# A change to a kernel

A Trainium2 kernel in Tile for eight cores. Each change is traced through the code before it is run; then its result is given, and at the end why.

## The inputs

From the reference program:

~~~python
kernel_name = 'mk_flamingo_gated_d2_seqx_r8_1dc51c'
~~~

The reference program's inputs, by name, type and shape, before any split over the cores:

~~~text
x: bfloat16 [4, 256, 128]
ctx_1024: bfloat16 [4, 256, 128]
g_xattn: bfloat16 [2]
g_ffn: bfloat16 [2]
L0_xattn_Wq: bfloat16 [128, 128]
L0_xattn_Wk: bfloat16 [128, 128]
L0_xattn_Wv: bfloat16 [128, 128]
L0_xattn_gru_wih: bfloat16 [384, 128]
L0_xattn_gru_whh: bfloat16 [384, 128]
L0_xattn_gru_bih: bfloat16 [384]
L0_xattn_gru_bhh: bfloat16 [384]
L0_xattn_slot_norm_w: bfloat16 [128]
L0_xattn_input_norm_w: bfloat16 [128]
L0_ffn_gate_w: bfloat16 [8, 128]
L0_ffn_We: bfloat16 [8, 128, 128]
L1_xattn_Wq: bfloat16 [128, 64]
L1_xattn_bq: bfloat16 [64]
L1_xattn_Wk: bfloat16 [128, 64]
L1_xattn_bk: bfloat16 [64]
L1_xattn_Wv: bfloat16 [128, 64]
L1_xattn_bv: bfloat16 [64]
L1_xattn_Wo: bfloat16 [1024, 128]
L1_xattn_bo: bfloat16 [128]
L1_ffn_W1: bfloat16 [8, 128, 512]
L1_ffn_b1: bfloat16 [8, 512]
L1_ffn_W2: bfloat16 [8, 512, 128]
L1_ffn_b2: bfloat16 [8, 128]
L1_ffn_Wr: bfloat16 [128, 8]
L1_ffn_br: bfloat16 [8]
~~~

## The kernel

This version passes the check below.

~~~python
import concourse.bass as bass
from concourse import mybir
from concourse.masks import make_identity
F32 = mybir.dt.float32
BF = mybir.dt.bfloat16
ALU = mybir.AluOpType
AF = mybir.ActivationFunctionType
AX = mybir.AxisListType
def input_shard_spec():
    return {
        "x": (("core_a", "core_b"), None, None),
        "ctx_1024": (("core_a", "core_b"), None, None),
    }
def bf16_of(v):
    import ml_dtypes
    return float(ml_dtypes.bfloat16(v))
def kernel(tc, ins, outs):
    nc = tc.nc
    V, S, G, PE, SY = nc.vector, nc.scalar, nc.gpsimd, nc.tensor, nc.sync
    out = outs[0]
    with tc.sbuf_pool(name="sb", bufs=1) as sb, tc.psum_pool(name="ps", bufs=1) as ps:
        cnt = [0]
        def T(shape, dt=F32, name=None):
            cnt[0] += 1
            return sb.tile(shape, dt, name=name or f"t{cnt[0]}")
        def P(tag, shape=(128, 512), dt=F32):
            cnt[0] += 1
            return ps.tile(list(shape), dt, tag=tag, name=f"p{cnt[0]}")
        def row(name):
            return ins[name].rearrange("(o d) -> o d", o=1)
        def col(name):
            return ins[name].rearrange("(d o) -> d o", o=1)
        with tc.manual_schedule():
            xs = T([128, 2, 128], BF, "xs")
            cs = T([128, 2, 128], BF, "cs")
            wk = T([128, 128], BF, "wk")
            wq = T([128, 128], BF, "wq")
            wv = T([128, 128], BF, "wv")
            wih = T([128, 3, 128], BF, "wih")
            whh = T([128, 3, 128], BF, "whh")
            swb = T([128, 2], BF, "swb")
            bn = T([128, 128], BF, "bn")
            gt = T([128, 4], BF, "gt")
            gw = T([8, 128], BF, "gw")
            we = T([128, 8, 128], BF, "we")
            wq1 = T([128, 64], BF, "wq1")
            wk1 = T([128, 64], BF, "wk1")
            wv1 = T([128, 64], BF, "wv1")
            bqkv = T([64, 3], BF, "bqkv")
            wo = T([128, 8, 128], BF, "wo")
            bo0 = T([128, 128], BF, "bo0")
            wr = T([128, 8], BF, "wr")
            br0 = T([128, 8], BF, "br0")
            b14 = T([128, 8, 128], BF, "b14")
            b2r = T([128, 8, 128], BF, "b2r")
            w1 = T([128, 8, 512], BF, "w1")
            w2 = T([128, 8, 4, 128], BF, "w2")
            zt = T([128, 256], BF, "zt")
            def warm(n, bank):
                p = P(bank, (128, 256))
                for _ in range(n):
                    PE.matmul(p[:], lhsT=zt[:, 0:128], rhs=zt[:], start=True, stop=True)
            dum = T([128, 1], F32, "dum")
            dum2 = T([128, 1], F32, "dum2")
            ident = T([128, 128], BF, "ident")
            identf = T([128, 128], F32, "identf")
            mh = T([128, 4], F32, "mh")
            eps2 = T([128, 128], BF, "eps2")
            half0 = T([128, 128], BF, "half0")
            one0 = T([128, 128], BF, "one0")
            ones2 = T([128, 2], BF, "ones2")
            ghb = T([128, 384], BF, "ghb")
            blk = T([128, 4, 128], BF, "blk")
            ehi = bf16_of(1e-6)
            SY.dma_start(out=xs[:], in_=ins["x"][0].rearrange("(p t) d -> p t d", t=2))
            S.dma_start(out=cs[:], in_=ins["ctx_1024"][0].rearrange("(p t) d -> p t d", t=2))
            V.memset(zt[:], 0.0)
            V.memset(ident[:], 1.0)
            V.memset(dum[:], 0.0)
            V.memset(mh[:], -0.5)
            warm(1, "s0")
            halft = PE.snap((PE.partition_id() % 2) * 128)
            warm(6, "s0")
            halfv = V.snap(V.partition_id() % 2)
            G.affine_select(out=ident[:], in_=ident[:], compare_op=ALU.is_equal, fill=0.0, base=0, pattern=[[-1, 128]], channel_multiplier=1)
            SY.dma_start(out=wk[:], in_=ins["L0_xattn_Wk"][:, :])
            S.dma_start(out=wq[:], in_=ins["L0_xattn_Wq"][:, :])
            SY.dma_start(out=swb[:, 1:2], in_=col("L0_xattn_input_norm_w"))
            S.dma_start(out=wv[:], in_=ins["L0_xattn_Wv"][:, :])
            G.dma_start(out=swb[:, 0:1], in_=col("L0_xattn_slot_norm_w"))
            SY.dma_start(out=wih[:], in_=ins["L0_xattn_gru_wih"].rearrange("(t p) d -> p t d", p=128))
            G.dma_start(out=whh[:], in_=ins["L0_xattn_gru_whh"].rearrange("(t p) d -> p t d", p=128))
            S.activation(dum2[:], dum[:], AF.Exp)
            V.memset(ghb[:], 0.0)
            V.memset(eps2[:], 0.0)
            V.memset(half0[:], 0.0)
            V.memset(eps2[0:1, :], ehi)
            V.memset(eps2[32:33, :], 1e-6 - ehi)
            V.memset(half0[0:1, :], 0.5)
            V.memset(half0[32:33, :], 0.5)
            SY.dma_start(out=ghb[0:1, 0:256], in_=row("L0_xattn_gru_bih")[:, 0:256])
            SY.dma_start(out=ghb[32:33, :], in_=row("L0_xattn_gru_bhh"))
            SY.dma_start(out=bn[:], in_=row("L0_xattn_gru_bih")[:, 256:384].broadcast_to([128, 128]))
            SY.dma_start(out=gt[:, 0:2], in_=row("g_xattn").broadcast_to([128, 2]))
            SY.dma_start(out=gt[:, 2:4], in_=row("g_ffn").broadcast_to([128, 2]))
            SY.dma_start(out=we[:], in_=ins["L0_ffn_We"].rearrange("e d m -> d e m"))
            SY.dma_start(out=gw[:], in_=ins["L0_ffn_gate_w"][:, :])
            for i, (w, b) in enumerate((("q", wq1), ("k", wk1), ("v", wv1))):
                SY.dma_start(out=b[:], in_=ins["L1_xattn_W" + w][:, :])
                SY.dma_start(out=bqkv[:, i : i + 1], in_=col("L1_xattn_b" + w))
            SY.dma_start(out=wo[:], in_=ins["L1_xattn_Wo"].rearrange("(j p) d -> p j d", p=128))
            SY.dma_start(out=wr[:], in_=ins["L1_ffn_Wr"][:, :])
            def rpow(o, i):
                n = i.shape[1]
                G.tensor_tensor(o, i, mh[:, 0:n], op=ALU.pow)
            st = T([128, 2, 6], F32, "st")
            mv = T([128, 2, 2], F32, "mv")
            junk = T([128, 256], F32, "junk")
            pv = T([128, 6], F32, "pv")
            pr = T([128, 6], F32, "pr")
            xc = T([128, 2, 128], BF, "xc")
            xcT = T([128, 256], BF, "xcT")
            ctxT = T([128, 256], BF, "ctxT")
            swf = T([128, 2], F32, "swf")
            m1 = T([128, 128], BF, "m1")
            g = T([128, 256], BF, "g")
            ctxw = T([128, 256], BF, "ctxw")
            wvT = T([128, 128], BF, "wvT")
            vcT = T([128, 256], BF, "vcT")
            wihT = T([128, 384], BF, "wihT")
            vp = T([128, 2, 384], BF, "vp")
            whhT = T([128, 384], BF, "whhT")
            dr = T([128, 2, 128], BF, "dr")
            th = T([128, 4], F32, "th")
            thh = T([128, 2], F32, "thh")
            H = T([128, 2, 128], F32, "H0")
            HT = T([128, 256], BF, "HT0")
            hh = T([128, 128], F32, "hh")
            V.tensor_copy(identf[:], ident[:])
            for t in range(2):
                V.bn_stats(st[:, t, :], xs[:, t, :])
            pc = P("t0", (128, 2, 128), BF)
            for t in range(2):
                PE.transpose(pc[:, t, :], cs[:, t, :], ident[:])
            for t in range(2):
                V.bn_aggr(mv[:, t, :], st[:, t, :])
            def ttr_c(t):
                V.tensor_tensor_reduce(out=junk[:, t * 128 : t * 128 + 128], in0=cs[:, t, :], in1=cs[:, t, :], scale=1 / 128, scalar=1e-6, op0=ALU.mult, op1=ALU.add, accum_out=pv[:, 4 + t : 5 + t])
            V.tensor_scalar(xc[:, 0, :], xs[:, 0, :], mv[:, 0, 0:1], None, op0=ALU.subtract)
            V.tensor_scalar(pv[:, 0:2], mv[:, :, 1], 1.0 + 1e-6, 1e-11, op0=ALU.mult, op1=ALU.add)
            V.tensor_scalar(pv[:, 2:4], mv[:, :, 1], 0.25, 0.25e-5, op0=ALU.mult, op1=ALU.add)
            G.memset(ones2[:], 1.0)
            rpow(pr[:, 0:4], pv[:, 0:4])
            V.tensor_scalar(xc[:, 1, :], xs[:, 1, :], mv[:, 1, 0:1], None, op0=ALU.subtract)
            V.tensor_copy(swf[:, 1:2], swb[:, 1:2])
            ttr_c(0)
            V.tensor_scalar(ctxw[:], pc[:].rearrange("p a b -> p (a b)"), swf[:, 1:2], None, op0=ALU.mult)
            ttr_c(1)
            rpow(pr[:, 4:6], pv[:, 4:6])
            warm(2, "s0")
            pm = P("a0", (128, 128))
            PE.matmul(pm[:], lhsT=wk[:], rhs=wq[:], start=True, stop=True)
            S.copy(m1[:], pm[:])
            px = P("t1", (128, 2, 128), BF)
            for t in range(2):
                PE.transpose(px[:, t, :], xc[:, t, :], ident[:])
            S.copy(ctxT[:], pc[:].rearrange("p a b -> p (a b)"))
            V.tensor_copy(xcT[:], px[:].rearrange("p a b -> p (a b)"))
            V.tensor_scalar(swf[:, 0:1], swb[:, 0:1], 128.0 ** -0.5, None, op0=ALU.mult)
            warm(2, "s0")
            pg = []
            for mt in range(2):
                p = P(("a1", "s1")[mt], (128, 128))
                PE.matmul(p[:], lhsT=m1[:], rhs=ctxw[:, mt * 128 : mt * 128 + 128], start=True, stop=True)
                pg.append(p)
            pwv = P("g0", (128, 128), BF)
            PE.transpose(pwv[:], wv[:], ident[:])
            S.activation(g[:, 0:128], pg[0][:], AF.Copy, scale=swf[:, 0:1])
            S.copy(wvT[:], pwv[:])
            V.tensor_scalar(g[:, 128:256], pg[1][:], swf[:, 0:1], None, op0=ALU.mult)
            def row_bcast(rs):
                rp = P("t0", (128, 256))
                for t in range(2):
                    PE.transpose(rp[:, t * 128 : t * 128 + 128], rs[:, t : t + 1].to_broadcast([128, 128]), identf[:])
                return rp
            def scores(HT, halves):
                sp = [P(f"s{i}", (128, 256)) for i in range(2)]
                if halves:
                    for k in range(2):
                        for mt in range(2):
                            PE.matmul(sp[mt][:, k * 128 : k * 128 + 128], lhsT=g[:, mt * 128 : mt * 128 + 128], rhs=HT[:, k * 128 : k * 128 + 128], start=True, stop=True)
                else:
                    for mt in range(2):
                        PE.matmul(sp[mt][:], lhsT=g[:, mt * 128 : mt * 128 + 128], rhs=HT[:], start=True, stop=True)
                return sp
            rp = row_bcast(pr)
            rbc = T([128, 256], F32, "rbc0")
            S.copy(rbc[:], rp[:])
            for t in range(2):
                V.tensor_scalar(dr[:, t, :], ident[:], pr[:, 2 + t : 3 + t], None, op0=ALU.mult)
            sp = scores(xcT, False)
            pvc = P("g1", (128, 256))
            PE.matmul(pvc[:], lhsT=wvT[:], rhs=ctxw[:], start=True, stop=True)
            ph = P("t1", (128, 2, 128))
            for t in range(2):
                PE.matmul(ph[:, t, :], lhsT=xc[:, t, :], rhs=dr[:, t, :], start=True, stop=True)
            pw = P("a0", (128, 3, 128), BF)
            for t in range(3):
                PE.transpose(pw[:, t, :], wih[:, t, :], ident[:])
            S.copy(vcT[:], pvc[:])
            S.copy(wihT[:, 256:384], pw[:, 2, :])
            S.copy(HT[:], ph[:].rearrange("p a b -> p (a b)"))
            pwh = P("g0", (128, 3, 128), BF)
            for t in range(3):
                PE.transpose(pwh[:, t, :], whh[:, t, :], ident[:])
            for t in range(2):
                G.tensor_scalar(H[:, t, :], xc[:, t, :], pr[:, 2 + t : 3 + t], 0.0, op0=ALU.mult, op1=ALU.add)
            G.tensor_scalar(hh[:], H[:, 0, :], 0.5, 0.0, op0=ALU.mult, op1=ALU.add)
            G.memset(one0[:], 0.0)
            G.memset(one0[0:1, :], 1.0)
            G.memset(bo0[:], 0.0)
            G.memset(br0[:], 0.0)
            G.memset(b2r[:], 0.0)
            G.memset(b14[:], 0.0)
            SY.dma_start(out=bo0[0:1, :], in_=row("L1_xattn_bo"))
            SY.dma_start(out=br0[0:1, :], in_=row("L1_ffn_br"))
            SY.dma_start(out=b14[0:4, :, :], in_=ins["L1_ffn_b1"].rearrange("e (c h) -> c e h", c=4))
            SY.dma_start(out=b2r[0:1, :, :], in_=ins["L1_ffn_b2"].rearrange("(o e) d -> o e d", o=1))
            SY.dma_start(out=w1[:], in_=ins["L1_ffn_W1"].rearrange("e d h -> d e h"))
            SY.dma_start(out=w2[:], in_=ins["L1_ffn_W2"].rearrange("e (c p) d -> p e c d", p=128))
            W = {}
            def late_pre():
                cen = T([128, 128], BF, "cen")
                V.tensor_scalar(cen[:], ident[:], -1.0 / 128, None, op0=ALU.add)
                W["cen"] = cen
            def late_small():
                gs = T([8, 1])
                V.tensor_reduce(gs[:], gw[:], axis=AX.X, op=ALU.add)
                ident2 = T([128, 64], BF, "ident2")
                V.tensor_tensor(ident2[:], ident[:, 0:64], ident[:, 64:128], op=ALU.add)
                V.tensor_scalar(gs[:], gs[:], 1.0 / 128, None, op0=ALU.mult)
                bf32 = T([64, 3])
                V.tensor_copy(bf32[:], bqkv[:])
                bqb = T([64, 128], BF, "bqb")
                V.tensor_scalar(bqb[:], bqkv[:, 0:1].to_broadcast([64, 128]), 0.125, None, op0=ALU.mult)
                W["ident2"], W["gs"], W["bf32"], W["bqb"] = ident2, gs, bf32, bqb
            def late_small2():
                gwc = T([8, 128])
                V.tensor_scalar(gwc[:], gw[:], W["gs"][:, 0:1], None, op0=ALU.subtract)
                W["gwc"] = gwc
                V.tensor_scalar(thh[:, 0:1], th[:, 0:1], 0.25, None, op0=ALU.mult)
                V.tensor_scalar(thh[:, 1:2], th[:, 0:1], -0.5, None, op0=ALU.mult)
            wec = T([128, 8, 128], BF, "wec")
            wecf = wec[:].rearrange("p e m -> p (e m)")
            W["wecf"] = wecf
            def late_g0():
                wef = we[:].rearrange("p e m -> p (e m)")
                W["pe"] = [P(f"a{i}") for i in range(2)]
                for i in range(2):
                    if i == 1:
                        yield
                    PE.matmul(W["pe"][i][:], lhsT=W["cen"][:], rhs=wef[:, i * 512 : i * 512 + 512], start=True, stop=True)
            def late_e0():
                V.tensor_copy(wecf[:, 0:512], W["pe"][0][:])
                S.copy(wecf[:, 512:1024], W["pe"][1][:])
            def late_g1():
                pk = P("a0")
                for i, w in enumerate((wk1, wv1)):
                    PE.matmul(pk[0:64, i * 256 : i * 256 + 256], lhsT=w[:], rhs=ctxT[:], start=True, stop=True)
                yield
                po = P("a1")
                PE.matmul(po[:, 0:8], lhsT=W["gwc"][:], rhs=identf[0:8, 0:8], start=True, stop=True)
                PE.matmul(po[0:64, 256:384], lhsT=wq1[:], rhs=ident[:], start=True, stop=True)
                for j in range(8):
                    PE.matmul(po[0:64, 128:256], lhsT=W["ident2"][:], rhs=wo[:, j, :], start=j == 0, stop=j == 7)
                W["pk"], W["po"] = pk, po
            kT = T([64, 256], BF, "kT")
            vT = T([64, 256], BF, "vT")
            gwT = T([128, 8], F32, "gwT")
            wos = T([64, 128], BF, "wos")
            wqT = T([64, 128], BF, "wqT")
            ak = T([128, 256], BF, "ak")
            bqk = T([128, 256], F32, "bqk")
            v1 = T([128, 2, 128], BF, "v1")
            def late_e1():
                pk, po = W["pk"], W["po"]
                for i, dst in ((0, kT), (1, vT)):
                    S.activation(dst[:], pk[0:64, i * 256 : i * 256 + 256], AF.Identity, bias=W["bf32"][:, i + 1 : i + 2])
                qs = T([64, 1])
                V.tensor_reduce(qs[:], po[0:64, 256:384], axis=AX.X, op=ALU.add)
                V.tensor_copy(gwT[:], po[:, 0:8])
                V.tensor_scalar(qs[:], qs[:], 1.0 / 128, None, op0=ALU.mult)
                V.tensor_copy(wos[:], po[0:64, 128:256])
                V.tensor_scalar(wqT[:], po[0:64, 256:384], qs[:, 0:1], 0.125, op0=ALU.subtract, op1=ALU.mult)
            def late_g2():
                pa = P("a0", (128, 2, 256))
                PE.matmul(pa[:, 0, :], lhsT=wqT[:], rhs=kT[:], start=True, stop=True)
                PE.matmul(pa[:, 1, :], lhsT=W["bqb"][:], rhs=kT[:], start=True, stop=True)
                yield
                pb = P("a1", (128, 2, 128))
                for t in range(2):
                    PE.matmul(pb[:, t, :], lhsT=one0[:], rhs=bo0[:], start=True, stop=False)
                    PE.matmul(pb[:, t, :], lhsT=vT[:, t * 128 : t * 128 + 128], rhs=wos[:], start=False, stop=True)
                W["pa"], W["pb"] = pa, pb
            def late_e2():
                S.copy(ak[:], W["pa"][:, 0, :])
                S.copy(bqk[:], W["pa"][:, 1, :])
                S.copy(v1[:], W["pb"][:])
            x1 = T([128, 128], F32, "x1")
            xown = T([128, 128], F32, "xown")
            hx = T([128, 128], F32, "hx")
            rs = None
            for it in range(3):
                last = it == 2
                tiles = [0] if last else [0, 1]
                nt = len(tiles)
                if it > 0:
                    ss = T([128, 2], F32, f"ss{it}")
                    rs = T([128, 2], F32, f"rs{it}")
                    for t in range(2):
                        V.tensor_tensor_reduce(out=junk[:, t * 128 : t * 128 + 128], in0=H[:, t, :], in1=H[:, t, :], scale=1 / 128, scalar=4e-6, op0=ALU.mult, op1=ALU.add, accum_out=ss[:, t : t + 1])
                    rpow(rs[:], ss[:])
                    if not last:
                        G.tensor_scalar(hh[:], H[:, 0, :], 0.5, 0.0, op0=ALU.mult, op1=ALU.add)
                    HT = T([128, 256], BF, f"HT{it}")
                    for t in range(2):
                        p = P(f"t{t}", (128, 128))
                        PE.transpose(p[:], H[:, t, :], identf[:])
                        S.copy(HT[:, t * 128 : t * 128 + 128], p[:])
                    scp = scores(HT, True)
                    sp = [T([128, 256], F32, f"sp{it}{i}") for i in range(2)]
                    for i in range(2):
                        S.copy(sp[i][:], scp[i][:])
                    if it == 1:
                        S.activation(th[:], gt[:], AF.Tanh)
                        late_e0()
                        late_small()
                    else:
                        Hown = T([128, 128], F32, "Hown")
                        V.tensor_copy(Hown[:], H[:, bass.ds(halfv, 1), :].rearrange("p a b -> p (a b)"))
                        V.tensor_copy(xown[:], xs[:, bass.ds(halfv, 1), :].rearrange("p a b -> p (a b)"))
                        V.tensor_scalar(hx[:], Hown[:], thh[:, 0:1], None, op0=ALU.mult)
                        late_e1()
                    warm(3, "g0")
                    rbc = row_bcast(rs)
                def own(ap, t):
                    return ap[:, bass.ds(halft, 128)] if last else ap[:, t * 128 : t * 128 + 128]
                ssb = T([128, 2, 256], F32, f"ssb{it}")
                E = T([128, 2, 256], BF, f"E{it}")
                sm = T([128, 2], F32, f"sm{it}")
                rb = T([128, 2], BF, f"rb{it}")
                mx = T([128, 2], F32, f"mx{it}")
                nmx = T([128, 2], F32, f"nmx{it}")
                v2 = T([128, 2, 384], BF, f"v2{it}")
                for mt in range(2):
                    V.tensor_tensor_reduce(out=ssb[:, mt, :], in0=sp[mt][:], in1=rbc[:], scale=pr[:, 4 + mt : 5 + mt], scalar=-3.0e38, op0=ALU.mult, op1=ALU.max, accum_out=mx[:, mt : mt + 1])
                    if it == 0 and mt == 0:
                        V.tensor_scalar(wihT[:, 0:256], pw[:, 0:2, :].rearrange("p a b -> p (a b)"), 0.5, None, op0=ALU.mult)
                    V.tensor_scalar(nmx[:, mt : mt + 1], mx[:, mt : mt + 1], -1.0, None, op0=ALU.mult)
                    S.activation(E[:, mt, :], ssb[:, mt, :], AF.Exp, bias=nmx[:, mt : mt + 1], accum_out=sm[:, mt : mt + 1])
                if it == 0:
                    V.tensor_scalar(whhT[:], pwh[:].rearrange("p a b -> p (a b)"), 0.25, None, op0=ALU.mult)
                    pvp = []
                    for t in range(2):
                        p = P(f"s{t}", (128, 384))
                        PE.matmul(p[:], lhsT=vcT[:, t * 128 : t * 128 + 128], rhs=wihT[:], start=True, stop=True)
                        pvp.append(p)
                ghp = []
                for t in tiles:
                    p = P(f"a{t}", (128, 384))
                    PE.matmul(p[:], lhsT=half0[:], rhs=ghb[:], start=True, stop=False)
                    ghp.append(p)
                for t in tiles:
                    PE.matmul(ghp[t][:], lhsT=own(HT, t), rhs=whhT[:], start=False, stop=True)
                gxp = [P(f"g{t}", (128, 256)) for t in tiles]
                den = P("t0", (128, 2))
                PE.matmul(den[:], lhsT=eps2[:], rhs=ones2[:], start=True, stop=False)
                if it > 0:
                    warm(5 if it == 1 else 7, "s1")
                ghz = T([128, 2, 256], BF, f"ghz{it}")
                ghn = T([128, 2, 128], F32, f"ghn{it}")
                for t in tiles:
                    S.copy(ghz[:, t, :], ghp[t][:, 0:256])
                for t in tiles:
                    S.copy(ghn[:, t, :], ghp[t][:, 256:384])
                rd = T([128, 2], F32, f"rd{it}")
                dd = T([128, 2, 128], BF, f"dd{it}")
                def dens(mt):
                    for t in tiles:
                        PE.matmul(den[:, t : t + 1], lhsT=own(E[:, mt, :], t), rhs=rb[:, mt : mt + 1], start=False, stop=mt == 1 and t == tiles[-1])
                gxn = {}
                def gxn_mm(t):
                    gxn[t] = P(("t1", "t0")[t], (128, 128))
                    PE.matmul(gxn[t][:], lhsT=dd[:, t, :], rhs=bn[:], start=True, stop=False)
                    for mt in range(2):
                        PE.matmul(gxn[t][:], lhsT=own(E[:, mt, :], t), rhs=v2[:, mt, 256:384], start=False, stop=False)
                rbf = T([128, 2], F32, f"rbf{it}")
                for mt in range(2):
                    if it == 0:
                        V.reciprocal(rbf[:, mt : mt + 1], sm[:, mt : mt + 1])
                    with nc.allow_low_precision(reason="bf16 matmul operand"):
                        V.reciprocal(rb[:, mt : mt + 1], sm[:, mt : mt + 1])
                    if it == 0:
                        V.tensor_scalar(v2[:, mt, 0:256], pvp[mt][:, 0:256], pr[:, 4 + mt : 5 + mt], rbf[:, mt : mt + 1], op0=ALU.mult, op1=ALU.mult)
                    else:
                        V.tensor_scalar(v2[:, mt, :], vp[:, mt, :], rb[:, mt : mt + 1], None, op0=ALU.mult)
                dens(0)
                dens(1)
                for t in tiles:
                    V.tensor_scalar(dd[:, t, :], ident[:], den[:, t : t + 1], None, op0=ALU.mult)
                    if t == 0:
                        V.reciprocal(rd[:, 0:nt], den[:, 0:nt])
                    PE.matmul(gxp[t][:], lhsT=own(E[:, 0, :], t), rhs=v2[:, 0, 0:256], start=True, stop=False)
                for t in tiles:
                    PE.matmul(gxp[t][:], lhsT=own(E[:, 1, :], t), rhs=v2[:, 1, 0:256], start=False, stop=False)
                    PE.matmul(gxp[t][:], lhsT=dd[:, t, :], rhs=ghz[:, t, :], start=False, stop=True)
                if it == 0:
                    for mt in range(2):
                        V.tensor_scalar(v2[:, mt, 256:384], pvp[mt][:, 256:384], pr[:, 4 + mt : 5 + mt], rbf[:, mt : mt + 1], op0=ALU.mult, op1=ALU.mult)
                for t in tiles:
                    gxn_mm(t)
                if it == 0:
                    late_pre()
                if it == 1:
                    late_small2()
                late = (late_g0, late_g1, late_g2)[it]()
                next(late)
                tz = T([128, 2, 256], F32, f"tz{it}")
                zH = T([128, 2, 128], F32, f"zH{it}")
                zz = T([128, 2, 128], F32, f"zz{it}")
                nn = T([128, 2, 128], F32, f"nn{it}")
                tt = T([128, 2, 128], BF, f"tt{it}")
                mm = T([128, 2, 128], F32, f"mm{it}")
                for k in range(2):
                    for t in tiles:
                        sl = slice(k * 128, k * 128 + 128)
                        S.activation(tz[:, t, sl], gxp[t][:, sl], AF.Tanh, scale=rd[:, t : t + 1])
                for t in tiles:
                    V.scalar_tensor_tensor(tt[:, t, :], tz[:, t, 0:128], 1.0, ghn[:, t, :], op0=ALU.add, op1=ALU.mult)
                for t in tiles:
                    PE.matmul(gxn[t][:], lhsT=dd[:, t, :], rhs=tt[:, t, :], start=False, stop=True)
                    S.activation(nn[:, t, :], gxn[t][:], AF.Tanh, scale=rd[:, t : t + 1])
                for _ in late:
                    pass
                warm((0, 2, 3)[it], "s1")
                if it == 0:
                    for t in range(2):
                        S.activation(vp[:, t, :], pvp[t][:], AF.Copy, scale=pr[:, 4 + t : 5 + t])
                    G.memset(blk[:], 1.0)
                    G.affine_select(out=blk[:], in_=blk[:], compare_op=ALU.is_equal, fill=0.0, base=0, pattern=[[-1, 4], [0, 128]], channel_multiplier=1)
                if last:
                    late_e2()
                    V.scalar_tensor_tensor(zz[:, 0, :], tz[:, 0, 128:256], 1.0, hx[:], op0=ALU.add, op1=ALU.mult)
                    V.tensor_tensor(zH[:, 0, :], zz[:, 0, :], xown[:], op=ALU.add)
                    V.scalar_tensor_tensor(mm[:, 0, :], tz[:, 0, 128:256], 1.0, nn[:, 0, :], op0=ALU.subtract, op1=ALU.mult)
                    V.scalar_tensor_tensor(x1[:], mm[:, 0, :], thh[:, 1:2], zH[:, 0, :], op0=ALU.mult, op1=ALU.add)
                else:
                    G.tensor_scalar(zz[:, 1, :], tz[:, 1, 128:256], 0.5, 0.5, op0=ALU.mult, op1=ALU.add)
                    G.tensor_tensor(zH[:, 1, :], zz[:, 1, :], H[:, 1, :], op=ALU.mult)
                    V.scalar_tensor_tensor(zH[:, 0, :], tz[:, 0, 128:256], 1.0, hh[:], op0=ALU.add, op1=ALU.mult)
                    Hn = T([128, 2, 128], F32, f"H{it + 1}")
                    for t in tiles:
                        V.scalar_tensor_tensor(mm[:, t, :], tz[:, t, 128:256], 1.0, nn[:, t, :], op0=ALU.subtract, op1=ALU.mult)
                    for t in tiles:
                        V.tensor_tensor(Hn[:, t, :], zH[:, t, :], mm[:, t, :], op=ALU.subtract)
                    H = Hn
            stx = T([128, 9], F32, "stx")
            ec = T([128, 1], F32, "ec")
            G.memset(ec[:], 2.718281828459045)
            G.memset(stx[:, 6:8], 0.0)
            G.memset(stx[:, 8:9], 128e-5)
            blkf = blk[:].rearrange("p c t -> p (c t)")
            def stats(x, name):
                mv = T([128, 2], F32, name + "m")
                r = T([128, 1], F32, name + "r")
                V.bn_stats(stx[:, 0:6], x[:])
                V.bn_aggr(mv[:], stx[:])
                rpow(r[:], mv[:, 1:2])
                return mv[:, 0:1], r
            p = P("t0", (128, 128))
            PE.transpose(p[:], x1[:], identf[:])
            _, r1 = stats(x1, "l1")
            warm(2, "s1")
            x1Tf = T([128, 128], F32, "x1Tf")
            S.copy(x1Tf[:], p[:])
            x1Tb = T([128, 128], BF, "x1Tb")
            S.copy(x1Tb[:], p[:])
            lgp = P("t1", (128, 8))
            PE.matmul(lgp[:], lhsT=x1Tf[:], rhs=gwT[:], start=True, stop=True)
            yp = []
            cuts = ((0, 256, "g0"), (256, 640, "g1"), (640, 1024, "s0"))
            for a, b, tag in cuts:
                p = P(tag)
                PE.matmul(p[:, 0 : b - a], lhsT=x1Tb[:], rhs=wecf[:, a:b], start=True, stop=True)
                yp.append(p)
            ys = T([128, 8, 128], BF, "ys")
            ysf = ys[:].rearrange("p e m -> p (e m)")
            m8 = T([128, 8], F32, "m8")
            d0 = T([128, 8], F32, "d0")
            e0 = T([128, 8], F32, "e0")
            me = T([128, 8], F32, "me")
            sw0 = T([128, 1], F32, "sw0")
            S.copy(ysf[:, 0:256], yp[0][:, 0:256])
            V.max(m8[:], lgp[:])
            V.tensor_scalar(d0[:], lgp[:], m8[:, 0:1], None, op0=ALU.subtract)
            S.activation(e0[:], d0[:], AF.Exp, scale=r1[:, 0:1])
            V.tensor_copy(ysf[:, 256:640], yp[1][:, 0:384])
            V.scalar_tensor_tensor(me[:], lgp[:], m8[:, 1:2], e0[:], op0=ALU.is_ge, op1=ALU.mult, accum_out=sw0[:])
            S.copy(ysf[:, 640:1024], yp[2][:, 0:384])
            warm(6, "a0")
            dg = T([128, 8, 128], BF, "dg")
            p = P("s1", (128, 128))
            rw0 = T([128, 1], F32, "rw0")
            for e in (0, 4, 1, 2, 5, 3, 6, 7):
                if e == 6:
                    V.reciprocal(rw0[:], sw0[:])
                if e < 4:
                    V.tensor_scalar(dg[:, e, :], ident[:], me[:, e : e + 1], None, op0=ALU.mult)
                elif e < 6:
                    G.tensor_scalar(dg[:, e, :], ident[:], me[:, e : e + 1], 0.0, op0=ALU.mult, op1=ALU.add)
                else:
                    S.activation(dg[:, e, :], ident[:], AF.Copy, scale=me[:, e : e + 1])
            for i, e in enumerate((0, 1, 4, 2, 3, 6, 5, 7)):
                PE.matmul(p[:], lhsT=dg[:, e, :], rhs=ys[:, e, :], start=i == 0, stop=i == 7)
            fac0 = T([128, 1], F32, "fac0")
            V.tensor_scalar(fac0[:], rw0[:], r1[:, 0:1], th[:, 2:3], op0=ALU.mult, op1=ALU.mult)
            x2 = T([128, 128], F32, "x2")
            V.scalar_tensor_tensor(x2[:], p[:], fac0[:, 0:1], x1[:], op0=ALU.mult, op1=ALU.add)
            warm(2, "a0")
            p = P("t0", (128, 128))
            PE.transpose(p[:], x2[:], identf[:])
            warm(2, "a0")
            _, r2v = stats(x2, "l2")
            x2T = T([128, 128], BF, "x2T")
            S.copy(x2T[:], p[:])
            p = P("s0", (128, 256))
            PE.matmul(p[:], lhsT=x2T[:], rhs=ak[:], start=True, stop=True)
            warm(10, "a0")
            s2 = T([128, 256], F32, "s2")
            V.scalar_tensor_tensor(s2[:], p[:], r2v[:, 0:1], bqk[:], op0=ALU.mult, op1=ALU.add)
            nm2 = T([128, 1], F32, "nm2")
            V.tensor_reduce(nm2[:], s2[:], axis=AX.X, op=ALU.max, negate=True)
            pb = T([128, 2, 128], BF, "pb")
            sm2 = T([128, 1], F32, "sm2")
            S.activation(pb[:].rearrange("p a b -> p (a b)"), s2[:], AF.Exp, bias=nm2[:, 0:1], accum_out=sm2[:])
            dum3 = T([128, 1], F32, "dum3")
            S.activation(dum3[:], sm2[:], AF.Gelu)
            pT = T([128, 256], BF, "pT")
            ap_ = P("s1", (128, 128))
            pps = [P(f"t{i}", (128, 128), BF) for i in range(2)]
            for t in range(2):
                PE.transpose(pps[t][:], pb[:, t, :], ident[:])
            ra = T([128, 1], F32, "ra")
            V.reciprocal(ra[:], sm2[:])
            for t in range(2):
                V.tensor_copy(pT[:, t * 128 : t * 128 + 128], pps[t][:])
                PE.matmul(ap_[:], lhsT=pT[:, t * 128 : t * 128 + 128], rhs=v1[:, t, :], start=t == 0, stop=t == 1)
            V.tensor_tensor(ra[:], ra[:], th[:, 1:2], op=ALU.mult)
            x3 = T([128, 128], F32, "x3")
            V.scalar_tensor_tensor(x3[:], ap_[:], ra[:, 0:1], x2[:], op0=ALU.mult, op1=ALU.add)
            hps = []
            def hbias(e, tag):
                hp = P(tag)
                PE.matmul(hp[:], lhsT=b14[:, e, :], rhs=blkf, start=True, stop=False)
                hps.append(hp)
            for e in range(7):
                hbias(e, ("a0", "a1", "g0", "g1", "s0", "s1", "t1")[e])
            m3v, r3 = stats(x3, "l3")
            xn = T([128, 128], BF, "xn")
            V.tensor_scalar(xn[:], x3[:], m3v, r3[:, 0:1], op0=ALU.subtract, op1=ALU.mult)
            p = P("t0", (128, 128), BF)
            PE.transpose(p[:], xn[:], ident[:])
            xnT = T([128, 128], BF, "xnT")
            V.tensor_copy(xnT[:], p[:])
            lg2 = P("t0", (128, 8))
            PE.matmul(lg2[:], lhsT=one0[:], rhs=br0[:], start=True, stop=False)
            PE.matmul(lg2[:], lhsT=xnT[:], rhs=wr[:], start=False, stop=True)
            def up(e):
                for c in range(4):
                    PE.matmul(hps[e][:, c * 128 : c * 128 + 128], lhsT=w1[:, e, c * 128 : c * 128 + 128], rhs=xnT[:], start=False, stop=c == 3)
            hTs = {}
            def gelu(e):
                hT = T([128, 512], BF, f"hT{e}")
                S.activation(hT[:], hps[e][:], AF.Gelu)
                hTs[e] = hT
            n8 = T([128, 8], F32, "n8")
            d2 = T([128, 1], F32, "d2")
            ed = T([128, 1], F32, "ed")
            k1 = T([128, 8], F32, "k1")
            k2 = T([128, 8], F32, "k2")
            mg = T([128, 8], F32, "mg")
            sw = T([128, 1], F32, "sw")
            rw = T([128, 1], F32, "rw")
            w3 = T([128, 8], F32, "w3")
            up(0)
            gelu(0)
            V.max(n8[:], lg2[:])
            V.tensor_tensor(d2[:], n8[:, 1:2], n8[:, 0:1], op=ALU.subtract)
            G.tensor_tensor(ed[:], ec[:], d2[:], op=ALU.pow)
            V.tensor_scalar(k1[:], lg2[:], n8[:, 0:1], None, op0=ALU.is_ge)
            V.scalar_tensor_tensor(k2[:], lg2[:], n8[:, 1:2], k1[:], op0=ALU.is_ge, op1=ALU.subtract)
            V.scalar_tensor_tensor(mg[:], k2[:], ed[:, 0:1], k1[:], op0=ALU.mult, op1=ALU.add, accum_out=sw[:])
            V.reciprocal(rw[:], sw[:])
            V.tensor_scalar(w3[:], mg[:], rw[:, 0:1], th[:, 3:4], op0=ALU.mult, op1=ALU.mult)
            ytiles = {}
            def ybank(e, tag):
                y = P(tag, (128, 128))
                ytiles[e] = y
                PE.matmul(y[:], lhsT=one0[:], rhs=b2r[:, e, :], start=True, stop=False)
            def down(e):
                y = ytiles[e]
                for c in range(4):
                    PE.matmul(y[:], lhsT=hTs[e][:, c * 128 : c * 128 + 128], rhs=w2[:, e, c, :], start=False, stop=c == 3)
            acc = {0: x3, 1: None}
            def accum(e, final=False):
                a = T([128, 128], BF if final else F32, f"x4_{e}")
                k = e % 2
                if acc[k] is None:
                    V.tensor_scalar(a[:], ytiles[e][:], w3[:, e : e + 1], None, op0=ALU.mult)
                else:
                    V.scalar_tensor_tensor(a[:], ytiles[e][:], w3[:, e : e + 1], acc[k][:], op0=ALU.mult, op1=ALU.add)
                acc[k] = a
            def y(e, tag):
                ybank(e, tag)
                down(e)
            for e in range(1, 4):
                up(e)
                gelu(e)
            y(0, "a0")
            up(4)
            gelu(4)
            y(1, "a1")
            up(5)
            gelu(5)
            y(2, "t0")
            up(6)
            gelu(6)
            y(3, "g1")
            hbias(7, "g0")
            up(7)
            gelu(7)
            for e in range(4):
                accum(e)
            ab = T([128, 128], F32, "ab")
            V.tensor_tensor(ab[:], acc[0][:], acc[1][:], op=ALU.add)
            for e in range(4, 8):
                y(e, ("s0", "s1", "t1", "a0")[e - 4])
                acc[e % 2] = ab
                accum(e, e == 7)
                ab = acc[e % 2]
            x4 = acc[1]
        every = T([128, 8, 128], BF, "every")
        with tc.collective(replica_groups=[list(range(8))], shared_outs=[every[:]], sems=1) as cc:
            (recv,) = cc.sems
            cc.remote_dma_broadcast_einops(every[:], x4[:], remote_sem=recv, repeat="R p f -> S p R f")
            cc.wait_inc(recv, 16, acquire=[every[:]])
        SY.dma_start(out=out[:, :, :].rearrange("b (p h) f -> p b h f", h=2), in_=every[:].rearrange("p (b h) f -> p b h f", h=2))
~~~

## The check

Each version is built for the chip and then run in the instruction-level simulator with its race detector on. The run must end, and the outputs must be finite and agree with the reference within bounds. A version can fail by a data race, a semaphore race, a deadlock, NaN or inf, wrong values, a read of memory that it has not written, or a refusal by the build. The simulator fills memory that was never written with NaN and refuses most reads of bytes that still belong to an earlier tile. Tile gives a tile its slot at its first write; tiles of one tag take their slots in the order in which the code first writes them, while other ready work may be reordered; a deadlock over slots is found when the kernel is built. The race detector takes semaphore waits and drains, with what follows from them, as order. Queue order serves between TensorE's matmuls and transposes, except in the row-tile case below; on another engine it does not order a compute instruction's write after an earlier compute instruction's read, whatever the distance. It also counts as data races, when nothing orders them, two engines on one PSUM bank and 32-partition quadrant, reads included; two matmuls from different row tiles of one tiling mode into one bank and quadrant; and two Pool instructions in which different Q7 cores both read or both write the same 16 partitions, the cores being counted from each operand's start partition. A wait on an engine's compute instruction covers its earlier compute instructions. Most reads of SBUF or PSUM bytes last written under another tensor's name are refused, padding included.

## Change 1, to the kernel above

~~~diff
--- before.py
+++ after.py
@@ -82,22 +82,16 @@
             halft = PE.snap((PE.partition_id() % 2) * 128)
             warm(6, "s0")
             halfv = V.snap(V.partition_id() % 2)
+            G.dma_start(out=swb[:, 1:2], in_=col("L0_xattn_input_norm_w"))
             G.affine_select(out=ident[:], in_=ident[:], compare_op=ALU.is_equal, fill=0.0, base=0, pattern=[[-1, 128]], channel_multiplier=1)
             SY.dma_start(out=wk[:], in_=ins["L0_xattn_Wk"][:, :])
             S.dma_start(out=wq[:], in_=ins["L0_xattn_Wq"][:, :])
-            SY.dma_start(out=swb[:, 1:2], in_=col("L0_xattn_input_norm_w"))
+            SY.dma_start(out=swb[:, 0:1], in_=col("L0_xattn_slot_norm_w"))
             S.dma_start(out=wv[:], in_=ins["L0_xattn_Wv"][:, :])
-            G.dma_start(out=swb[:, 0:1], in_=col("L0_xattn_slot_norm_w"))
             SY.dma_start(out=wih[:], in_=ins["L0_xattn_gru_wih"].rearrange("(t p) d -> p t d", p=128))
             G.dma_start(out=whh[:], in_=ins["L0_xattn_gru_whh"].rearrange("(t p) d -> p t d", p=128))
             S.activation(dum2[:], dum[:], AF.Exp)
             V.memset(ghb[:], 0.0)
-            V.memset(eps2[:], 0.0)
-            V.memset(half0[:], 0.0)
-            V.memset(eps2[0:1, :], ehi)
-            V.memset(eps2[32:33, :], 1e-6 - ehi)
-            V.memset(half0[0:1, :], 0.5)
-            V.memset(half0[32:33, :], 0.5)
             SY.dma_start(out=ghb[0:1, 0:256], in_=row("L0_xattn_gru_bih")[:, 0:256])
             SY.dma_start(out=ghb[32:33, :], in_=row("L0_xattn_gru_bhh"))
             SY.dma_start(out=bn[:], in_=row("L0_xattn_gru_bih")[:, 256:384].broadcast_to([128, 128]))
@@ -122,6 +116,7 @@
             xcT = T([128, 256], BF, "xcT")
             ctxT = T([128, 256], BF, "ctxT")
             swf = T([128, 2], F32, "swf")
+            cen = T([128, 128], BF, "cen")
             m1 = T([128, 128], BF, "m1")
             g = T([128, 256], BF, "g")
             ctxw = T([128, 256], BF, "ctxw")
@@ -137,6 +132,7 @@
             HT = T([128, 256], BF, "HT0")
             hh = T([128, 128], F32, "hh")
             V.tensor_copy(identf[:], ident[:])
+            V.tensor_scalar(cen[:], ident[:], -1.0 / 128, None, op0=ALU.add)
             for t in range(2):
                 V.bn_stats(st[:, t, :], xs[:, t, :])
             pc = P("t0", (128, 2, 128), BF)
@@ -152,8 +148,8 @@
             G.memset(ones2[:], 1.0)
             rpow(pr[:, 0:4], pv[:, 0:4])
             V.tensor_scalar(xc[:, 1, :], xs[:, 1, :], mv[:, 1, 0:1], None, op0=ALU.subtract)
+            ttr_c(0)
             V.tensor_copy(swf[:, 1:2], swb[:, 1:2])
-            ttr_c(0)
             V.tensor_scalar(ctxw[:], pc[:].rearrange("p a b -> p (a b)"), swf[:, 1:2], None, op0=ALU.mult)
             ttr_c(1)
             rpow(pr[:, 4:6], pv[:, 4:6])
@@ -184,7 +180,7 @@
                     PE.transpose(rp[:, t * 128 : t * 128 + 128], rs[:, t : t + 1].to_broadcast([128, 128]), identf[:])
                 return rp
             def scores(HT, halves):
-                sp = [P(f"s{i}", (128, 256)) for i in range(2)]
+                sp = [P(("g" if halves else "s") + str(i), (128, 256)) for i in range(2)]
                 if halves:
                     for k in range(2):
                         for mt in range(2):
@@ -204,18 +200,26 @@
             ph = P("t1", (128, 2, 128))
             for t in range(2):
                 PE.matmul(ph[:, t, :], lhsT=xc[:, t, :], rhs=dr[:, t, :], start=True, stop=True)
-            pw = P("a0", (128, 3, 128), BF)
-            for t in range(3):
+            pw = P("a0", (128, 2, 128), BF)
+            for t in range(2):
                 PE.transpose(pw[:, t, :], wih[:, t, :], ident[:])
+            pwn = P("a1", (128, 128), BF)
+            PE.transpose(pwn[:], wih[:, 2, :], ident[:])
             S.copy(vcT[:], pvc[:])
-            S.copy(wihT[:, 256:384], pw[:, 2, :])
             S.copy(HT[:], ph[:].rearrange("p a b -> p (a b)"))
+            S.copy(wihT[:, 256:384], pwn[:])
             pwh = P("g0", (128, 3, 128), BF)
             for t in range(3):
                 PE.transpose(pwh[:, t, :], whh[:, t, :], ident[:])
             for t in range(2):
                 G.tensor_scalar(H[:, t, :], xc[:, t, :], pr[:, 2 + t : 3 + t], 0.0, op0=ALU.mult, op1=ALU.add)
             G.tensor_scalar(hh[:], H[:, 0, :], 0.5, 0.0, op0=ALU.mult, op1=ALU.add)
+            G.memset(half0[:], 0.0)
+            G.memset(eps2[:], 0.0)
+            G.memset(half0[0:1, :], 0.5)
+            G.memset(half0[32:33, :], 0.5)
+            G.memset(eps2[0:1, :], ehi)
+            G.memset(eps2[32:33, :], 1e-6 - ehi)
             G.memset(one0[:], 0.0)
             G.memset(one0[0:1, :], 1.0)
             G.memset(bo0[:], 0.0)
@@ -229,10 +233,6 @@
             SY.dma_start(out=w1[:], in_=ins["L1_ffn_W1"].rearrange("e d h -> d e h"))
             SY.dma_start(out=w2[:], in_=ins["L1_ffn_W2"].rearrange("e (c p) d -> p e c d", p=128))
             W = {}
-            def late_pre():
-                cen = T([128, 128], BF, "cen")
-                V.tensor_scalar(cen[:], ident[:], -1.0 / 128, None, op0=ALU.add)
-                W["cen"] = cen
             def late_small():
                 gs = T([8, 1])
                 V.tensor_reduce(gs[:], gw[:], axis=AX.X, op=ALU.add)
@@ -259,10 +259,11 @@
                 for i in range(2):
                     if i == 1:
                         yield
-                    PE.matmul(W["pe"][i][:], lhsT=W["cen"][:], rhs=wef[:, i * 512 : i * 512 + 512], start=True, stop=True)
-            def late_e0():
+                    PE.matmul(W["pe"][i][:], lhsT=cen[:], rhs=wef[:, i * 512 : i * 512 + 512], start=True, stop=True)
+            def late_e0(pvp):
                 V.tensor_copy(wecf[:, 0:512], W["pe"][0][:])
-                S.copy(wecf[:, 512:1024], W["pe"][1][:])
+                for t in range(2):
+                    S.activation(vp[:, t, :], pvp[t][:], AF.Copy, scale=pr[:, 4 + t : 5 + t])
             def late_g1():
                 pk = P("a0")
                 for i, w in enumerate((wk1, wv1)):
@@ -333,7 +334,7 @@
                         S.copy(sp[i][:], scp[i][:])
                     if it == 1:
                         S.activation(th[:], gt[:], AF.Tanh)
-                        late_e0()
+                        late_e0(pvp)
                         late_small()
                     else:
                         Hown = T([128, 128], F32, "Hown")
@@ -341,7 +342,7 @@
                         V.tensor_copy(xown[:], xs[:, bass.ds(halfv, 1), :].rearrange("p a b -> p (a b)"))
                         V.tensor_scalar(hx[:], Hown[:], thh[:, 0:1], None, op0=ALU.mult)
                         late_e1()
-                    warm(3, "g0")
+                    warm(3, "t1")
                     rbc = row_bcast(rs)
                 def own(ap, t):
                     return ap[:, bass.ds(halft, 128)] if last else ap[:, t * 128 : t * 128 + 128]
@@ -355,7 +356,7 @@
                 for mt in range(2):
                     V.tensor_tensor_reduce(out=ssb[:, mt, :], in0=sp[mt][:], in1=rbc[:], scale=pr[:, 4 + mt : 5 + mt], scalar=-3.0e38, op0=ALU.mult, op1=ALU.max, accum_out=mx[:, mt : mt + 1])
                     if it == 0 and mt == 0:
-                        V.tensor_scalar(wihT[:, 0:256], pw[:, 0:2, :].rearrange("p a b -> p (a b)"), 0.5, None, op0=ALU.mult)
+                        V.tensor_scalar(wihT[:, 0:256], pw[:].rearrange("p a b -> p (a b)"), 0.5, None, op0=ALU.mult)
                     V.tensor_scalar(nmx[:, mt : mt + 1], mx[:, mt : mt + 1], -1.0, None, op0=ALU.mult)
                     S.activation(E[:, mt, :], ssb[:, mt, :], AF.Exp, bias=nmx[:, mt : mt + 1], accum_out=sm[:, mt : mt + 1])
                 if it == 0:
@@ -376,13 +377,14 @@
                 den = P("t0", (128, 2))
                 PE.matmul(den[:], lhsT=eps2[:], rhs=ones2[:], start=True, stop=False)
                 if it > 0:
-                    warm(5 if it == 1 else 7, "s1")
+                    warm(5 if it == 1 else 7, "t1")
                 ghz = T([128, 2, 256], BF, f"ghz{it}")
                 ghn = T([128, 2, 128], F32, f"ghn{it}")
-                for t in tiles:
-                    S.copy(ghz[:, t, :], ghp[t][:, 0:256])
-                for t in tiles:
-                    S.copy(ghn[:, t, :], ghp[t][:, 256:384])
+                def gh_evict():
+                    for t in tiles:
+                        S.copy(ghz[:, t, :], ghp[t][:, 0:256])
+                    for t in tiles:
+                        S.copy(ghn[:, t, :], ghp[t][:, 256:384])
                 rd = T([128, 2], F32, f"rd{it}")
                 dd = T([128, 2, 128], BF, f"dd{it}")
                 def dens(mt):
@@ -400,10 +402,15 @@
                         V.reciprocal(rbf[:, mt : mt + 1], sm[:, mt : mt + 1])
                     with nc.allow_low_precision(reason="bf16 matmul operand"):
                         V.reciprocal(rb[:, mt : mt + 1], sm[:, mt : mt + 1])
-                    if it == 0:
+                    if it == 0 and mt == 0:
+                        rcb = T([128, 1], F32, "rcb")
+                        V.tensor_tensor(rcb[:], pr[:, 4:5], rbf[:, 0:1], op=ALU.mult)
+                        S.activation(v2[:, 0, 0:256], pvp[0][:, 0:256], AF.Copy, scale=rcb[:, 0:1])
+                    elif it == 0:
                         V.tensor_scalar(v2[:, mt, 0:256], pvp[mt][:, 0:256], pr[:, 4 + mt : 5 + mt], rbf[:, mt : mt + 1], op0=ALU.mult, op1=ALU.mult)
                     else:
                         V.tensor_scalar(v2[:, mt, :], vp[:, mt, :], rb[:, mt : mt + 1], None, op0=ALU.mult)
+                gh_evict()
                 dens(0)
                 dens(1)
                 for t in tiles:
@@ -419,12 +426,11 @@
                         V.tensor_scalar(v2[:, mt, 256:384], pvp[mt][:, 256:384], pr[:, 4 + mt : 5 + mt], rbf[:, mt : mt + 1], op0=ALU.mult, op1=ALU.mult)
                 for t in tiles:
                     gxn_mm(t)
-                if it == 0:
-                    late_pre()
                 if it == 1:
                     late_small2()
                 late = (late_g0, late_g1, late_g2)[it]()
-                next(late)
+                if last:
+                    next(late)
                 tz = T([128, 2, 256], F32, f"tz{it}")
                 zH = T([128, 2, 128], F32, f"zH{it}")
                 zz = T([128, 2, 128], F32, f"zz{it}")
@@ -442,10 +448,9 @@
                     S.activation(nn[:, t, :], gxn[t][:], AF.Tanh, scale=rd[:, t : t + 1])
                 for _ in late:
                     pass
-                warm((0, 2, 3)[it], "s1")
+                warm((0, 2, 3)[it], "g1")
                 if it == 0:
-                    for t in range(2):
-                        S.activation(vp[:, t, :], pvp[t][:], AF.Copy, scale=pr[:, 4 + t : 5 + t])
+                    S.copy(wecf[:, 512:1024], W["pe"][1][:])
                     G.memset(blk[:], 1.0)
                     G.affine_select(out=blk[:], in_=blk[:], compare_op=ALU.is_equal, fill=0.0, base=0, pattern=[[-1, 4], [0, 128]], channel_multiplier=1)
                 if last:
~~~

### Trace

1. The hunks in order:
- `swb[:, 1:2]` loads from the Pool queue ahead of `affine_select`; `swb[:, 0:1]` loads from SP. Six V memsets of `eps2` and `half0` go.
- `cen` becomes an early V op on `ident`; `ttr_c(0)` swaps with the `swf` copy.
- `scores` with halves uses tags g0/g1 instead of s0/s1.
- `pw` shrinks to two blocks in a0; `pwn` takes the third in a1.
- Six `G.memset` calls on `half0` and `eps2` arrive after `hh`.
- `late_pre` goes; `late_e0(pvp)` now makes `vp`; the warms move to t1 and g1.
- `gh_evict` comes after the reciprocals; `rcb` lets S make `v2[:, 0, 0:256]`; `next(late)` runs only on the last trip; `wecf[:, 512:1024]` is copied in trip 0.

2. Does either `swb` column lack a writer? Column 1 comes from `G.dma_start(out=swb[:, 1:2], ...)`, column 0 from `SY.dma_start(out=swb[:, 0:1], ...)`. Both precede the `swf` copies, and the pool tracks DMA to reader. These are plain copies, legal on either queue.

3. `cen` is written after `affine_select` on `ident` and read by `late_g0` through the closure. The old `W["cen"]` reader is gone too, so no missing name remains. The `ttr_c(0)` swap touches junk, `pv` and `swf`, which are disjoint.

4. Can `pvp` holding s0/s1 until trip 1 close a cycle? In trip 0, `pvp` takes s0/s1 after V has read both score tiles. Its last reads are `S.activation(vp[:, t, :], pvp[t][:], ...)` in `late_e0`, trip 1. Between them, `scores(HT, True)` asks for g0/g1, and the warms that follow `late_e0` in trip 1 ask for t1. The trip-end warms ask for g1, with n = 0 in trip 0, so nothing is written there. The next s tile written is s1 in `warm(2, "s1")` after the loop. No cycle over s tags.

5. Tags g0/g1: before the loop come `pwv` then `pwh` in g0 and `pvc` in g1, then trip 0 has `gxp` in both, read by the `tz` activations. Trip 1 scores wait for those and are freed by `S.copy(sp[i][:], scp[i][:])`. Then `gxp` again, `tz`, and `warm(2, "g1")`. Trip 2 has `gxp` in g0 only; g1 holds `scp[1]`, already copied when `warm(3, "g1")` is reached. Every release precedes the next writer on its engine stream.

6. Tags t0/t1: trip 1 writes H transposes, copied to `HT`; `warm(3, "t1")`; `rp` in t0; `den` in t0 after both score reductions; `warm(5, "t1")`; then `gxn[0]` in t1 and `gxn[1]` in t0 after `dd` and `rd` read `den`. No S or V instruction that must free a slot sits behind a PE need of that slot.

7. Tags a0/a1, up to trip 1's `ghp`: `pm`, `pw`, `ghp[0]`, `pe[0]`, `ghp[0]` in a0; `pg[0]`, `pwn`, `ghp[1]`, `pe[1]`, `ghp[1]` in a1. `pw` is read by V only and `pwn` by S only. `pe[0]` is read by V in trip 1 and `pe[1]` by S at the end of trip 0, both ahead of the trip-1 `ghp` matmuls. Generators run fully in `for _ in late`, so `pe[1]` exists before its copy, and in trip 1 `gwc` exists before `late_g1`.

8. Is `v2[:, 0, 0:256]` still right? `rcb` is `pr[:, 4:5] * rbf[:, 0:1]`, and S scales `pvp[0][:, 0:256]` by it: the same product up to rounding. V reads `pvp[1]` in the other bank. Where S and V share one `pvp` bank, the tile-level bank tracker serializes them. `gh_evict` follows on S and needs only `ghp`, so S cannot block itself.

9. The new Pool memsets run in this order: `half0[:]`, `eps2[:]`, `half0[0:1, :]`, `half0[32:33, :]`, `eps2[0:1, :]`, `eps2[32:33, :]`, then `one0[:]`, `one0[0:1, :]`, `bo0[:]`. Values and writers are complete before PE's first `half0` and `eps2` reads. Start partition 32 is a quadrant boundary.

10. Which Q7 core writes partitions 32 to 47? For a memset starting at 0 it is core 2. For `half0[32:33, :]`, counted from its own start partition 32, it is core 0. So `eps2[:]` (core 2) and `half0[32:33, :]` (core 0) both write in partitions 32-47. So do `eps2[32:33, :]` (core 0) and the following `one0[:]` (core 2). Before the change every Pool operand here started at partition 0, so cores always matched.

11. Is something ordering those pairs? The Trainium skill's GPSIMD page states that consecutive Pool instructions are no barrier between the Q7 cores and that a semaphore wait is needed where one reads partitions that a different core wrote in the preceding one. Tile can derive a wait for `half0[:]` before `half0[32:33, :]`, since the bytes overlap. That wait does not cover `eps2[:]`, which is issued later than `half0[:]`. `eps2` and `half0` are different tiles, so no byte dependency exists between them. Likewise `one0[:]` shares no bytes with `eps2[32:33, :]`, and no wait on it is printed.

12. Could an incidental wait close it? The rule names two Pool instructions whose different cores both write the same 16 partitions, without asking for the same bytes. For `eps2[32:33, :]` against `one0[:]`, the latter's first write depends on no earlier Pool memset, and its tile has a fresh slot. Queue order alone does not serve on Pool, so the pair stays open in the printed lines.

13. Weighing: slots, values, first writers and operands all close. The open place is the pair of one-row Pool memsets at partition 32 beside full-height Pool memsets, with cores 0 and 2 on partitions 32-47 and no dependency between the tiles. If Tile adds a wait between all such Pool instructions, the version passes; no page says that it does. The forecast is a data race reported on those memsets.

Verdict before the run: it fails with a data race (chance of passing: 35 in 100).

### Result

The version passed the check.

## Why change 1 passed

A near version deadlocked:

~~~text
concourse.bass_interp.DeadlockException: Deadlock detected!
Tile p129_425 (needed by I-427, InstMatmult from kernel.py::187) is waiting for a slot of tag 's0' of pool 'ps' (bufs=1); all of that tag's slots are held by p99_326.
If the tiles on a line above must be live at the same time, raise bufs= for their tag or give some of them another tag.
Core 0, ins I-428, InstMatmult from kernel.py::187 deadlocked waiting for instruction I-427, InstMatmult from kernel.py::187 to start in instruction I-428
Core 0, ins I-429, InstMatmult from kernel.py::187 deadlocked waiting for instruction I-427, InstMatmult from kernel.py::187 to start in instruction I-429
[cut]
~~~

From that version to this one:

~~~diff
--- before.py
+++ after.py
@@ -181,5 +181,5 @@
                 return rp
             def scores(HT, halves):
-                sp = [P(f"s{i}", (128, 256)) for i in range(2)]
+                sp = [P(("g" if halves else "s") + str(i), (128, 256)) for i in range(2)]
                 if halves:
                     for k in range(2):
@@ -343,5 +343,5 @@
                         V.tensor_scalar(hx[:], Hown[:], thh[:, 0:1], None, op0=ALU.mult)
                         late_e1()
-                    warm(3, "g0")
+                    warm(3, "t1")
                     rbc = row_bcast(rs)
                 def own(ap, t):
@@ -378,5 +378,5 @@
                 PE.matmul(den[:], lhsT=eps2[:], rhs=ones2[:], start=True, stop=False)
                 if it > 0:
-                    warm(5 if it == 1 else 7, "s1")
+                    warm(5 if it == 1 else 7, "t1")
                 ghz = T([128, 2, 256], BF, f"ghz{it}")
                 ghn = T([128, 2, 128], F32, f"ghn{it}")
@@ -449,5 +449,5 @@
                 for _ in late:
                     pass
-                warm((0, 2, 3)[it], "s1")
+                warm((0, 2, 3)[it], "g1")
                 if it == 0:
                     S.copy(wecf[:, 512:1024], W["pe"][1][:])
~~~

The place most likely to break is the slot of `pvp`. Change 1 moves the read `S.activation(vp[:, t, :], pvp[t][:], ...)` out of trip 0 into `late_e0(pvp)`, which trip 1 calls after `S.copy(sp[i][:], scp[i][:])`. So `pvp` keeps tags s0 and s1 across the loop edge.

The line that keeps this right is `sp = [P(("g" if halves else "s") + str(i), (128, 256)) for i in range(2)]`. The near version had `P(f"s{i}", ...)` there. Its message says a matmul at `kernel.py::187` waits for tag 's0', held by p99_326. Counting from the hunk header, that line is the `halves` matmul. Counting the `T` and `P` calls, p99 is `pvp[0]`, and p129 is `sp[0]` of trip 1's `scores`. The cycle: the score matmul needs s0; s0 is freed by the `vp` activation; ScalarE's order puts that behind the score copies; the copies need the score matmul.

With g0 and g1, the previous holders are trip 0's `gxp`, whose last reads are the `tz` activations, earlier on ScalarE. In the kernel before the change, the `vp` activations ran in trip 0, so s0 and s1 were free. The deciding rule is the check's: a tile takes its tag's slot at its first write, with `bufs=1`. The message shows it.

The trace in hindsight. Step 12's conclusion and the forecast in step 13 went wrong. Step 12 took `eps2[32:33, :]` against `one0[:]` as a race "without asking for the same bytes". That follows the check's wording on 16 partitions, and the tiles are different, with no shared byte; still, the run reported no race on that pair. The pairs that do share bytes, such as `eps2[:]` and `eps2[32:33, :]`, are ones for which Tile derives a wait, as step 11 says for `half0`. The core count, 2 against 0, is right. The run reported nothing; whether bytes decided or some added wait did is not shown, and on a chip it is not run.

Step 4 reached the real risk and the g0/g1 change, and step 5 the slots that free g0 and g1. Step 4 did not state the ScalarE order that would close the cycle on s0.

To carry over. When a PSUM tile's last read is moved later past a loop edge, check that no earlier instruction on that same engine waits on a tile of the same tag. For Pool operands starting at different partitions, check whether different cores touch the same 16 partitions and whether a wait orders that pair.
